# A change to a kernel

A Trainium2 kernel in raw Bass. Each change is traced through the code before it is run; then its result is given, and at the end why.

## The inputs

From the reference program:

~~~python
kernel_name = 'mk_flamingo_gated_d1_seqx_r4_8be621'
~~~

The reference program's inputs, by name, type and shape:

~~~text
x: float32 [16, 128, 512]
ctx_1024: float32 [16, 128, 256]
fside_BxSx2_0: float32 [16, 128, 2]
g_xattn: float32 [1]
g_ffn: float32 [1]
L0_xattn_Wq: float32 [512, 512]
L0_xattn_Wkv: float32 [256, 1024]
L0_xattn_Wout: float32 [512, 512]
L0_xattn_bout: float32 [512]
L0_ffn_gate_w: float32 [16, 512]
L0_ffn_w1: float32 [16, 704, 512]
L0_ffn_w2: float32 [16, 512, 352]
L0_ffn_shared_w1: float32 [1408, 512]
L0_ffn_shared_w2: float32 [512, 704]
~~~

## The kernel

This version passes the check below. Parts that the changes do not touch are left out, as marked.

~~~python
from contextlib import ExitStack
import concourse.bass as bass
from concourse import mybir
F32 = mybir.dt.float32
F32R = mybir.dt.float32r
I32 = mybir.dt.int32
U32 = mybir.dt.uint32
ALU = mybir.AluOpType
ACT = mybir.ActivationFunctionType
AX = mybir.AxisListType
P = 128
BATCHES = 16
D = 512
DC = D // P
CTX = 256
CC = CTX // P
HEADS = 32
HD = D // HEADS
ANG = 8
GROUPS = 8
TOKENS = BATCHES * P
EXPERTS = 16
TOPK = 6
WIDTH = 352
WC = [(0, 128), (128, 128), (256, 96)]
SHARED = 2
BLOCK = 128
SLOTS = 2
CAP = TOKENS + BLOCK
ROWS = EXPERTS * CAP + 2 * BLOCK
BLOCKS = TOKENS * TOPK // BLOCK + EXPERTS
TILES = BLOCKS + BATCHES
STEPS = BLOCKS + SHARED * BATCHES
# ... lines 34 to 73 left out
def need(eng, sem, value):
    if isinstance(value, int) and value <= 0:
        return
    eng.wait_ge(sem, value)
# ... lines 78 to 82 left out
class Chain:
    def __init__(self, eng, sem, per, block):
        self.eng, self.sem, self.per, self.base, self.k = eng, sem, per, block * per, 0
# ... lines 86 to 105 left out
def build(nc, x, ctx_t, pos, wq, wkv, wout, bout, gates, gate_w, w1, w2, cf, out):
# ... lines 107 to 111 left out
    with ExitStack() as whole:
        def sb(stack, name, shape, dt=F32):
            return stack.enter_context(nc.sbuf_tensor(name, shape, dt))
        def twice(stack, raw_name, lo_name, shape):
            with nc.sbuf_tensor(raw_name, shape, F32) as raw:
                pass
            return raw, sb(stack, lo_name, shape, F32R)
        def sem(name):
            return whole.enter_context(nc.semaphore(name))
        bank = [whole.enter_context(nc.psum_tensor(f"bank{i}", [P, 512], F32)) for i in range(8)]
# ... lines 122 to 134 left out
        w_hi_made, w1_made, w2_made = sem("w_hi_made"), sem("w1_made"), sem("w2_made")
# ... lines 136 to 138 left out
        scattered = [sem(f"scattered{j}") for j in range(2)]
# ... lines 140 to 143 left out
        def split_w1(pool, e):
# ... lines 145 to 150 left out
            for d in range(DC):
                pool.wait_ge(w_hi_made, 11 * e + 2 * d + 2)
                for half in range(2):
                    nc.gpsimd.tensor_tensor(w1_lo[d][half][:, s], w1_raw[:, d, halves[half]],
                                            w1_hi[d][half][:, s].bitcast(F32), ALU.subtract).then_inc(w1_made, 1)
        def split_w2(pool, e):
# ... lines 157 to 161 left out
            for c, (_, m) in enumerate(WC):
                nc.gpsimd.tensor_tensor(w2_lo[c][0:m, s], w2_raw[0:m, c, :], w2_hi[c][0:m, s].bitcast(F32),
                                        ALU.subtract).then_inc(w2_made, 1)
        def load_after_split(pool, e):
            pool.wait_ge(w1_made, 8 * e)
            pool.wait_ge(w2_made, 3 * e)
            load_w(nc.gpsimd, e)
        phase_a(nc, sb, sem, bank, const, ident, table, table_dram, table_p, table_in, ends_i, pad_at, pads_out,
                slots_all, y_step, tanh2, scattered, load_w, split_w1, split_w2, load_after_split, twice,
                x, ctx_t, pos, wq, wkv, wout, bout, gates, gate_w, cf, rows, x1_rows, x2_rows)
        phase_b(nc, sb, sem, bank, const, ident, table, table_in, ends_i, pad_at, pads_out, slots_all, y_step, tanh2,
                scattered, split_w1, split_w2, load_after_split, w1_hi, w1_lo, w2_hi, w2_lo, w1_made, w2_made, h_mm, y_mm,
                rows, y_rows, x1_rows, x2_rows, out)
def phase_a(nc, sb, sem, bank, const, ident, table, table_dram, table_p, table_in, ends_i, pad_at, pads_out,
            slots_all, y_step, tanh2, scattered, load_w, split_w1, split_w2, load_after_split, twice,
            x, ctx_t, pos, wq, wkv, wout, bout, gates, gate_w, cf, rows, x1_rows, x2_rows):
    with ExitStack() as st:
# ... lines 179 to 186 left out
        kv_w = [w[:, 2048:4096].rearrange("p (c n) -> p c n", c=CC) for w in (w_hi, w_lo)]
# ... lines 188 to 208 left out
        v_one = two("v_one", [P, HEADS, HD + 1])
# ... lines 210 to 245 left out
        init_done, ones_done = sem("init_done"), sem("ones_done")
# ... lines 247 to 252 left out
        q_mm, k_mm, v_mm = sem("q_mm"), sem("k_mm"), sem("v_mm")
        q_rot, k_rot, q_rope_done, k_rope_done = sem("q_rot"), sem("k_rot"), sem("q_rope_done"), sem("k_rope_done")
        v_done, qt_mm, qt_done, kt_mm, kt_done = (sem(n) for n in ("v_done", "qt_mm", "qt_done", "kt_mm", "kt_done"))
        score_mm, shifted, exp_done, prob_mm, prob_done, pv_mm = (
            sem(n) for n in ("score_mm", "shifted", "exp_done", "prob_mm", "prob_done", "pv_mm"))
# ... lines 258 to 272 left out
        gate_cols, rank_cols = bank[1][:, 0:EXPERTS], bank[1][:, EXPERTS:2 * EXPERTS]
        neg_half, vpos, newt = t("neg_half", [P, 1]), t("vpos", [P, 1]), t("newt", [P, 1])
        newton1, newton2 = sem("newton1"), sem("newton2")
        passed_v, passed_p, passed_sp = sem("passed_v"), sem("passed_p"), sem("passed_sp")
# ... lines 277 to 283 stand in the diff
            return (at(ATTEND), u - back) if u >= back else (at(TAIL), u - back + GROUPS)
        @block.sync
        def _(sp):
            sp.dma_start(x_sb[0][:], x[0]).then_inc(x_in[0], 16)
# ... lines 288 to 292 left out
            def first_pads(experts):
                for e in experts:
                    first = sp.value_load(pad_at[0:1, e:e + 1], min_val=e * CAP, max_val=e * CAP + TOKENS)
                    sp.dma_start(rows[bass.ds(first, P), :], pad_zeros).then_inc(pads_out[0], 16)
            def one_round(at):
                if at(LOAD):
                    b, j, n = at(LOAD)
# ... lines 300 to 312 left out
                if at(PLACE):
# ... lines 314 to 317 left out
                    sp.dma_start(x2_rows[b], row[j][:, 0:D]).then_inc(x2_out[j], 16)
                    if isinstance(b, int) and b == BATCHES - 1:
# ... lines 320 to 323 left out
                        sp.dma_start(table_dram, table_p[0:BLOCKS, :]).then_inc(table_out, 16)
# ... lines 325 to 328 left out
            sp.wait_ge(x1_out, BATCHES * 16)
            for j in range(2):
                sp.wait_ge(x2_out[j], BATCHES // 2 * 16)
        @block.gpsimd
        def _(pool):
            g = nc.gpsimd
            for j in range(2):
                g.memset(v_one[j][:], 1.0).then_inc(ones_done, 1)
# ... lines 337 to 340 left out
            def pairs(out_t, cos, sin, chain, done, b):
# ... lines 342 to 346 left out
                g.tensor_tensor(o[:, :, 1], s[:, :, 0], c[:, :, 1], ALU.add).then_inc(done, 1)
            def rsqrt(stat, y, chain_sem, done, b):
# ... lines 349 to 355 left out
                for k in range(NEWTON):
# ... lines 357 to 360 left out
                    last = g.tensor_tensor(y[:], y[:], newt[:], ALU.mult)
# ... lines 362 to 364 left out
                    else:
                        last.then_inc(done, 1)
                ch.end()
            def scatter(b, j, n):
                waits_apart(pool, passed_p, (slot_done, b + 1), (wrow_done, b + 1))
                for k in range(TOPK):
                    g.indirect_dma_start(rows, bass.IndirectOffsetOnAxis(slots[j][:, k:k + 1], 0), row[j][:], None)\
                        .then_inc(scattered[j], 16)
# ... lines 373 to 378 left out
            def one_round(at):
                if at(PROJECT):
# ... lines 381 to 384 left out
                    pool.wait_ge(k_rot, 2 * (b + 1))
# ... lines 386 to 395 left out
                if at(PLACE):
                    if isinstance(at(PLACE)[0], int) and at(PLACE)[0] == BATCHES - 1:
                        pool.wait_ge(pv_mm, GROUPS * BATCHES)
# ... lines 399 to 404 left out
        def _(act):
# ... lines 406 to 410 left out
            def split_weights(name):
                lo, hi = parts[name]
                act.wait_ge(w_in[name], 16)
                a.activation(w_hi[:, lo:hi], w_raw[:, lo:hi], ACT.Copy).then_inc(w_hi_done, 1)
            def first_work(u):
                if u == 0:
                    split_weights("kv")
                if u == 1:
                    split_weights("o")
                    a.activation(gate_hi[:], gate_raw[:], ACT.Copy).then_inc(w_hi_done, 1)
            def attend(at, u):
                if at(ATTEND):
                    b = at(ATTEND)[0]
                    act.wait_ge(shifted, b * GROUPS + u + 1)
                    a.activation(soft[u % 2][:], soft[u % 2][:], ACT.Exp, scale=SCALE).then_inc(exp_done, 1)
                of, v = earlier(at, u, 1)
                if of:
                    b = of[0]
                    act.wait_ge(prob_mm, b * GROUPS + v + 1)
                    need(act, pv_mm, b * GROUPS + v - 1)
                    a.activation(soft_t[v % 2][:].rearrange("p c n -> p (c n)"), bank[4 + v % 2][:], ACT.Copy)\
                        .then_inc(prob_done, 1)
            def one_round(at):
                for u in range(GROUPS):
                    if at(PROJECT) and u == 0:
                        b = at(PROJECT)[0]
                        act.wait_ge(xt_mm, b + 1)
                        need(act, q_mm, b)
                        a.activation(xt_hi[:].rearrange("p c n -> p (c n)"), bank[0][:], ACT.Copy)\
                            .then_inc(xt_hi_done, 1)
                    if at(TAIL) and u == 3:
# ... lines 442 to 444 left out
                        a.activation(at_hi[:].rearrange("p c n -> p (c n)"), bank[1][:], ACT.Copy)\
                            .then_inc(at_hi_done, 1)
                    if at(PROJECT) and u == 5:
                        b, j, n = at(PROJECT)
                        act.wait_ge(qt_mm, b + 1)
                        need(act, score_mm, (b - 1) * GROUPS)
                        a.activation(q_t[j][:].rearrange("p c n -> p (c n)"), bank[0][:], ACT.Copy)\
# ... lines 452 to 457 stand in the diff
                        a.activation(k_t[j][:, :, 0, :], k4, ACT.Copy, scale=const[:, C_EVEN:C_EVEN + 1])\
# ... lines 459 to 465 stand in the diff
                        need(act, o_mm, b)
                        a.activation(ot[0][:].rearrange("p c n -> p (c n)"), bank[6][:], ACT.Copy)\
                            .then_inc(ot_done[0], 1)
                    if at(TAIL) and u == 1:
                        b = at(TAIL)[0]
                        act.wait_ge(pv_mm, (b + 1) * GROUPS)
                        need(act, o_mm, b)
                        a.activation(ot[1][:].rearrange("p c n -> p (c n)"), bank[7][:], ACT.Copy)\
# ... lines 474 to 487 stand in the diff
                        b, j, n = at(LOAD)
                        act.wait_ge(c_in, 16 * (b + 1))
                        need(act, v_mm, b)
                        need(act, c_lo_done, b)
                        a.activation(c_hi[:], c_raw[:], ACT.Copy).then_inc(c_hi_done, 1)
                    if at(TAIL) and u == 7:
# ... lines 494 to 496 left out
                        a.activation(x2_hi[:].rearrange("p c n -> p (c n)"), bank[1][:], ACT.Copy)\
# ... lines 498 to 503 left out
            rounds(act, BATCHES, DEPTH, PEELED, one_round)
        @block.tensor
        def _(pe):
            def three(dst, lhs, rhs, chunks, lhs_at, rhs_at):
                n = 0
                for c in range(chunks):
                    for l, r in ((0, 0), (0, 1), (1, 0)):
                        last = nc.tensor.matmul(dst, lhs_at(lhs[l], c), rhs_at(rhs[r], c),
                                                start=(n == 0), stop=(n == 3 * chunks - 1))
                        n += 1
                return last
            def four_transposes(dst, src):
                for c in range(DC):
                    last = nc.tensor.transpose(dst[:, c * P:(c + 1) * P], src[:, c * P:(c + 1) * P], ident)
                return last
            xt, ct, at_parts, x2 = (xt_hi, xt_lo), (c_hi, c_lo), (at_hi, at_lo), (x2_hi, x2_lo)
            pe.wait_ge(small_in, 16 * 5)
            pe.wait_ge(ones_done, 2)
            def scores(at, u):
                if at(ATTEND):
                    b, j, n = at(ATTEND)
                    if u == 0:
                        pe.wait_ge(qt_done, b + 1)
                        pe.wait_ge(kt_done, 2 * (b + 1))
                    r = 32 * (u % 4)
                    need(pe, shifted, b * GROUPS + u - 1)
                    for c in range(2):
                        ch = 2 * (u // 4) + c
                        last = nc.tensor.matmul(bank[2 + u % 2][:, c * 2 * P:(c + 1) * 2 * P],
# ... lines 533 to 535 left out
                    last.then_inc(score_mm, 1)
            def probs(at, u):
                of, v = earlier(at, u, 1)
                if of:
                    b = of[0]
                    pe.wait_ge(exp_done, b * GROUPS + v + 1)
                    need(pe, prob_done, b * GROUPS + v - 1)
                    for h in range(4):
                        last = nc.tensor.transpose(bank[4 + v % 2][:, h * P:(h + 1) * P], soft[v % 2][:, h, :], ident)
                    last.then_inc(prob_mm, 1)
            def values(at, u):
                of, v = earlier(at, u, 2)
                if of:
                    b, j, n = of
                    pe.wait_ge(prob_done, b * GROUPS + v + 1)
# ... lines 551 to 556 left out
                    for i in range(4):
                        h = (2 * (v // 4) + i // 2) * 8 + (v % 4) * 2 + i % 2
                        last = nc.tensor.matmul(bank[6 + v // 4][32 * i:32 * i + HD + 1, (v % 4) * P:(v % 4 + 1) * P],
                                                v_one[j][:, h, :], soft_t[v % 2][:, i, :], start=True, stop=True)
                    last.then_inc(pv_mm, 1)
# ... lines 562 to 568 stand in the diff
                        pe.wait_ge(w_lo_done, 1)
                    pe.wait_ge(xt_lo_done, b + 1)
                    three(bank[0][:], xt, q_w, DC, lambda t, c: t[:, c, :], lambda w, c: w[:, c, :]).then_inc(q_mm, 1)
                if u == 2:
                    if isinstance(b, int) and b == 0:
                        pe.wait_ge(w_lo_done, 2)
                    pe.wait_ge(c_lo_done, b + 1)
# ... lines 576 to 593 stand in the diff
                    four_transposes(bank[6 + u // 2], ot[u // 2][:].rearrange("p c n -> p (c n)")).then_inc(ot_mm, 1)
            def transpose_values(b, j, n):
                pe.wait_ge(attn_done, b + 1)
                need(pe, x2_lo_done, b)
                need(pe, gexp_done, b)
                four_transposes(bank[1], attn[:].rearrange("p h d -> p (h d)")).then_inc(at_mm, 1)
            def project_out(b, j, n):
# ... lines 601 to 603 left out
                three(bank[1][:], at_parts, o_w, DC, lambda t, c: t[:, c, :], lambda w, c: w[:, c, :])\
                    .then_inc(o_mm, 1)
            def transpose_row(b, j, n):
                pe.wait_ge(row_done, b + 1)
                need(pe, seen_done, b)
                four_transposes(bank[1], row[j]).then_inc(x2_mm, 1)
            def gate_logits(b, j, n):
# ... lines 611 to 613 left out
                three(gate_cols, x2, (gate_hi, gate_lo), DC, lambda t, c: t[:, c, :], lambda w, c: w[:, c, :])\
# ... lines 615 to 622 left out
            def count():
                pe.wait_ge(seen_done, BATCHES)
                nc.tensor.matmul(rank_cols, const[:, C_ONE:C_ONE + P], seen[:], start=True, stop=True)\
                    .then_inc(count_mm, 1)
            def one_round(at):
                for u in range(GROUPS):
# ... lines 629 to 635 left out
                    if at(PROJECT):
                        project(u, *at(PROJECT))
                    if u != 3:
                        probs(at, u)
                    if at(TAIL):
                        if u == 0:
                            tail(u, *at(TAIL))
                        if u == 7:
# ... lines 644 to 649 stand in the diff
                    if at(TAIL) and u == 3:
                        project_out(*at(TAIL))
                    if at(PLACE) and u == 7 and isinstance(at(PLACE)[0], int) and at(PLACE)[0] == BATCHES - 1:
                        count()
            rounds(pe, BATCHES, DEPTH, PEELED, one_round)
        @block.vector
        def _(dve):
            v = nc.vector
            def first_angles():
                dve.wait_ge(small_in, 16 * 5)
                for p in range(2):
                    o = ang[:, 0, :, 4 * p:4 * p + 4]
                    v.tensor_tensor(o, pos_in[:, :, p:p + 1].to_broadcast([P, BATCHES, 4]),
                                    const[:, None, C_FREQ:C_FREQ + 4].to_broadcast([P, BATCHES, 4]), ALU.mult)\
                        .then_inc(angles, 1)
                dve.wait_ge(angles, 2)
                v.tensor_scalar(ang[:, 1], ang[:, 0], TWO_PI / 4, None, ALU.add).then_inc(angles, 1)
                dve.wait_ge(angles, 3)
                v.tensor_scalar(turn[:], ang[:], 1 / TWO_PI, ROUND, ALU.mult, ALU.add).then_inc(angles, 1)
                dve.wait_ge(angles, 4)
                v.tensor_scalar(turn[:], turn[:], -ROUND, None, ALU.add).then_inc(angles, 1)
                dve.wait_ge(angles, 5)
                v.scalar_tensor_tensor(out=ang[:], in0=turn[:], scalar=-TWO_PI_HI, in1=ang[:], op0=ALU.mult, op1=ALU.add)\
                    .then_inc(angles, 1)
                dve.wait_ge(angles, 6)
                v.scalar_tensor_tensor(out=turn[:], in0=turn[:], scalar=-(TWO_PI - TWO_PI_HI), in1=ang[:],
                                       op0=ALU.mult, op1=ALU.add).then_inc(angles, 1)
# ... lines 677 to 681 left out
            def first_work(at, u):
# ... lines 683 to 689 left out
                if at(PROJECT) and at(PROJECT)[0] == 0:
# ... lines 691 to 693 left out
                    if u == 2:
                        for k in range(2):
                            v.memset(bank[6 + k][:], 0.0).then_inc(psum_zeros, 1)
                if at(PROJECT) and at(PROJECT)[0] == 1:
# ... lines 698 to 702 left out
            def rotate(src, cos_o, sin_o, b, done):
                s4 = src.rearrange("p (h a c) -> p h a c", h=HEADS, c=2)
                for k, dst in ((1, cos_o), (0, sin_o)):
                    one = sincos[:, k, bass.ds(b, 1), :].rearrange("p o a -> p (o a)")
                    last = v.tensor_tensor(dst[:].rearrange("p (h a c) -> p h a c", h=HEADS, c=2), s4,
                                           one[:, None, :, None].to_broadcast([P, HEADS, ANG, 2]), ALU.mult)
                    last.then_inc(done, 1)
            def load(u, b, j, n):
                if u == 2:
                    dve.wait_ge(x_in[j], 16 * (n + 1))
                    v.bn_stats(stats[:], x_sb[j][:]).then_inc(stats1_done, 1)
                    waits_apart(dve, passed_v, (stats1_done, b + 1), (xn_done, b))
                    v.bn_aggr(mean1[:], stats[:]).then_inc(var1, 1)
                if u == 5:
                    dve.wait_ge(c_hi_done, b + 1)
                    need(dve, v_mm, b)
                    v.tensor_tensor(c_lo[:], c_raw[:], c_hi[:].bitcast(F32), ALU.subtract).then_inc(c_lo_done, 1)
                if u == 6:
                    dve.wait_ge(var1, b + 1)
                    dve.wait_ge(rstd1_done, b + 1)
                    need(dve, xt_mm, b)
                    v.tensor_scalar(xn[:], x_sb[j][:], mean1[:, 0:1], rstd1[:, 0:1], ALU.subtract, ALU.mult)\
                        .then_inc(xn_done, 1)
            def project(u, b, j, n):
                if u == 0:
                    dve.wait_ge(xt_hi_done, b + 1)
                    need(dve, q_mm, b)
                    v.tensor_tensor(xt_lo[:].rearrange("p c n -> p (c n)"), bank[0][:],
                                    xt_hi[:].rearrange("p c n -> p (c n)").bitcast(F32), ALU.subtract)\
                        .then_inc(xt_lo_done, 1)
                if u == 1:
                    dve.wait_ge(q_mm, b + 1)
                    need(dve, qt_mm, b)
                    rotate(bank[0][:], q_cos, q_sin, b, q_rot)
                if u == 2:
                    dve.wait_ge(k_mm, b + 1)
                    need(dve, kt_mm, b)
                    rotate(bank[0][:], k_cos, k_sin, b, k_rot)
            def attend(u, b, j, n):
                dve.wait_ge(score_mm, b * GROUPS + u + 1)
                s3 = bank[2 + u % 2][:].rearrange("p (h n) -> p h n", h=4)
                v.tensor_reduce(smax[u % 2][:], s3, AX.X, ALU.max).then_inc(smax_done, 1)
                dve.wait_ge(smax_done, b * GROUPS + u + 1)
                need(dve, prob_mm, b * GROUPS + u - 1)
                v.tensor_tensor(soft[u % 2][:], s3, smax[u % 2][:, :, None].to_broadcast([P, 4, P]), ALU.subtract)\
                    .then_inc(shifted, 1)
# ... lines 749 to 755 left out
            def tail(u, b, j, n, ch):
                if u in (0, 2):
# ... lines 758 to 763 left out
                    for c in range(2):
                        src, scale = (w.rearrange("p (v a c e) -> p v a c e", v=4, a=2, c=2)[:, :, c]
                                      for w in (bank[6 + k][:], rsum[:, 16 * k:16 * k + 16]))
                        last = v.tensor_tensor(
# ... lines 768 to 771 left out
                        else:
                            last.then_inc(attn_done if k else half_read, 1)
# ... lines 774 to 782 left out
            def residual(b, j, n, ch):
# ... lines 784 to 786 left out
                v.scalar_tensor_tensor(out=x1[:], in0=proj, scalar=tanh2[:, 0:1], in1=x_res[:],
                                       op0=ALU.mult, op1=ALU.add).then_inc(x1_done, 1)
# ... lines 789 to 793 left out
            def gate(u, b, j, n, ch):
# ... lines 795 to 804 left out
                if u == 5:
# ... lines 806 to 820 left out
                    v.tensor_reduce(mask[:], pick[:].rearrange("p k e -> p e k"), AX.X, ALU.add).then_inc(mask_done, 1)
# ... lines 822 to 825 left out
            def place(b, j, n):
# ... lines 827 to 830 left out
                v.tensor_tensor(seen[:], seen[:], mask[:], ALU.add).then_inc(seen_done, 1)
# ... lines 832 to 841 left out
            def block_table():
                last = [0]
                def link(ins):
                    last[0] += 1
                    ins.then_inc(table_chain, 1)
                    dve.wait_ge(table_chain, last[0])
                dve.wait_ge(count_mm, 1)
                link(v.tensor_copy(cnt[:], rank_cols))
                v.tensor_tensor(pad_at[:], cnt[:], const[:, C_CAP:C_CAP + EXPERTS], ALU.add).then_inc(pads_done, 1)
# ... lines 851 to 907 left out
            rounds(dve, BATCHES, DEPTH, PEELED, one_round)
def phase_b(nc, sb, sem, bank, const, ident, table, table_in, ends_i, pad_at, pads_out, slots_all, y_step, tanh2,
            scattered, split_w1, split_w2, load_after_split, w1_hi, w1_lo, w2_hi, w2_lo, w1_made, w2_made, h_mm, y_mm,
            rows, y_rows, x1_rows, x2_rows, out):
    with ExitStack() as st:
        def two(name, shape, dt=F32):
            return [sb(st, f"{name}{j}", shape, dt) for j in range(2)]
        xr = two("xr", [P, ROW])
        pad_row = sb(st, "pad_row", [P, ROW])
# ... lines 917 to 920 left out
        y = two("y", [P, D])
        x1_t, gath = two("x1_t", [P, D]), two("gath", [P, TOPK, D])
        tree, comb, o_t = sb(st, "tree", [P, 3, D]), two("comb", [P, D]), two("o_t", [P, D])
        past, y_slots = sb(st, "past_ce", [P, BATCHES * 8]), sb(st, "y_slots", [P, BATCHES * 8], U32)
# ... lines 925 to 930 left out
        x_mm, x_hi_done, x_lo_done, meta_done = (sem(n) for n in ("x_mm", "xe_hi_done", "xe_lo_done", "meta_done"))
        silu_done, act_done, a_mm, a_hi_done, a_lo_done, y_done = (
            sem(n) for n in ("silu_done", "act_done", "a_mm", "a_hi_done", "a_lo_done", "y_done"))
        pad_zero, act_zero, tree_chain, comb_done = sem("pad_zero"), sem("act_zero"), sem("tree_chain"), sem("comb_done")
# ... lines 935 to 940 stand in the diff
            def static(i):
                return lambda d: (i + d, (i + d) % 2, (i + d) // 2)
            def looped(k, r):
                return lambda d: (2 * k + (r + d), (r + d) % 2, k + (r + d) // 2)
            for i in range(0, LOOP_FROM):
                one_step(i, static(i))
            with eng.Fori(LOOP_FROM // 2, LOOP_TO // 2) as k:
                for r in range(2):
# ... lines 949 to 954 stand in the diff
            return i is None or (0 <= i + d < STEPS and (i + d < BLOCKS or (i + d - BLOCKS) % SHARED == 0))
        def ends_tile(i, d):
            return i is None or (0 <= i + d < STEPS and (i + d < BLOCKS or (i + d - BLOCKS) % SHARED == SHARED - 1))
        def live(i, d):
            return i is None or 0 <= i + d < STEPS
        def routed(i, d):
            return i is None or i + d < BLOCKS
        def tile(i, at, d):
            if i is None or i + d < BLOCKS:
                return at(d)
            t = tile_of(i + d)
            return t, t % 2, t // 2
        @block.sync
        def _(sp):
            def pads(experts):
                for e in experts:
                    first = sp.value_load(pad_at[0:1, e:e + 1], min_val=e * CAP, max_val=e * CAP + TOKENS)
                    sp.dma_start(rows[bass.ds(first, P), :], pad_row[:]).then_inc(pads_out[e // 4], 16)
            def first_row(g):
                return sp.value_load(table[0:1, bass.ds(g * T_N + T_ROW, 1)], min_val=0, max_val=ROWS - BLOCK)
            def load(t, j, n):
                if isinstance(t, int) and t >= BLOCKS:
                    sp.wait_ge(x_mm, t - 1)
                    sp.dma_start(xr[j][:, 0:D], x2_rows[t - BLOCKS]).then_inc(x_in[j], 16)
                    return
                first = first_row(t)
                waits_apart(sp, passed, (x_mm, t - 1), (meta_done, t - 1))
                sp.dma_start(xr[j][:], rows[bass.ds(first, P), :]).then_inc(x_in[j], 16)
            def store(t, j, n):
                waits_apart(sp, passed, (y_done, t + 1))
# ... lines 985 to 989 left out
            for k in range(2):
                sp.wait_ge(scattered[k], 16 * TOPK * BATCHES // 2)
# ... lines 992 to 998 left out
            def one_step(i, at):
                if i == 0:
                    load(2, 0, 1)
                if i is not None and i < 3:
# ... lines 1003 to 1008 left out
                if live(i, -2) and routed(i, -2):
                    store(*at(-2))
                if i is None or starts_tile(i, 1):
                    t, j, n = tile(i, at, 1)
                    if not isinstance(t, int):
                        load(*at(3))
                    elif t + 2 < TILES:
# ... lines 1016 to 1023 stand in the diff
            for j in range(2):
# ... lines 1025 to 1030 stand in the diff
            def find_rows_of_y():
                for n, e in enumerate(range(EXPERTS - 1, 0, -1)):
                    need(pool, slot_chain, 2 * n)
                    nc.gpsimd.tensor_scalar(past[:], slots_all[:], float(e * CAP), y_step[:, e - 1:e],
                                            ALU.is_ge, ALU.mult).then_inc(slot_chain, 1)
                    pool.wait_ge(slot_chain, 2 * n + 1)
                    nc.gpsimd.tensor_tensor(slots_all[:], slots_all[:], past[:], ALU.add).then_inc(slot_chain, 1)
                pool.wait_ge(slot_chain, 2 * (EXPERTS - 1))
                nc.gpsimd.tensor_copy(y_slots[:], slots_all[:]).then_inc(slot_chain, 1)
            for e in range(2, EXPERTS + SHARED):
                if e == 4:
                    find_rows_of_y()
                last = BLOCKS if e == EXPERTS + SHARED - 1 else \
                    pool.value_load(ends_i[0:1, e - 2:e - 1], min_val=1, max_val=BLOCKS)
                waits_apart(pool, passed_pool, (h_mm, last))
                split_w1(pool, e)
                waits_apart(pool, passed_pool, (y_mm, last))
                split_w2(pool, e)
                if e + 1 < EXPERTS + SHARED:
                    load_after_split(pool, e + 1)
            pool.wait_ge(slot_chain, 2 * EXPERTS - 1)
            for j in range(2):
                pool.wait_ge(y_out[j], 16 * BLOCKS // 2)
            for b in range(BATCHES):
                need(pool, comb_done, b - 1)
                for k in range(TOPK):
# ... lines 1057 to 1060 left out
        def _(act_e):
            a = nc.scalar
            def y_out_of_psum(t, j, n):
                act_e.wait_ge(y_mm, t + 1)
                need(act_e, y_out[j], 16 * n)
                a.activation(y[j][:], y_bank[:], ACT.Copy).then_inc(y_done, 1)
            def x_high(t, j, n, before):
                act_e.wait_ge(x_mm, t + 1)
                need(act_e, h_mm, before)
                a.activation(x_hi[j][:].rearrange("p c n -> p (c n)"), x_bank[:], ACT.Copy).then_inc(x_hi_done, 1)
# ... lines 1071 to 1079 left out
            def one_step(i, at):
# ... lines 1081 to 1084 left out
                if starts_tile(i, 1):
# ... lines 1086 to 1088 left out
                    else:
                        before = BLOCKS + SHARED * (t - 1 - BLOCKS)
# ... lines 1091 to 1096 left out
        @block.tensor
        def _(pe):
            def transpose_x(t, j, n):
                pe.wait_ge(x_in[j], 16 * (n + 1))
                need(pe, x_lo_done, t)
                for c in range(DC):
                    last = nc.tensor.transpose(x_bank[:, c * P:(c + 1) * P], xr[j][:, c * P:(c + 1) * P], ident)
                last.then_inc(x_mm, 1)
            w1_reg, w2_reg = pe.alloc_register("w1_columns"), pe.alloc_register("w2_columns")
            def next_w1(i, at):
                if live(i, 0) and routed(i, 0):
                    pe.reg_load(w1_reg, table[0:1, bass.ds(at(0)[0] * T_N + T_W1, 1)])
            def next_w2(i, at):
                if live(i, -1) and routed(i, -1):
                    pe.reg_load(w2_reg, table[0:1, bass.ds(at(-1)[0] * T_N + T_W2, 1)])
            def up(i, at):
                g, j, n = at(0)
                t, jt, nt = tile(i, at, 0)
                if routed(i, 0):
                    cols = bass.ds(pe.snap(w1_reg, min_val=0, max_val=WIDTH), WIDTH)
# ... lines 1117 to 1123 stand in the diff
                    for xx, w in ((x_hi, w1_hi), (x_hi, w1_lo), (x_lo, w1_hi)):
                        for half, to in enumerate((g_bank, u_bank)):
                            last = nc.tensor.matmul(to[:, 0:WIDTH], xx[jt][:, d, :], w[d][half][:, cols],
                                                    start=(d == 0 and xx is x_hi and w is w1_hi),
                                                    stop=(d == DC - 1 and xx is x_lo))
                    if d == 1:
                        next_w2(i, at)
                last.then_inc(h_mm, 1)
            def transpose_act(g, j, n):
                pe.wait_ge(act_done, g + 1)
                need(pe, a_lo_done, g)
                for c in range(3):
                    last = nc.tensor.transpose(a_bank[:, c * P:(c + 1) * P], act[j][:, c * P:(c + 1) * P], ident)
                last.then_inc(a_mm, 1)
            def down(i, at):
                g, j, n = at(-2)
                t, jt, nt = tile(i, at, -2)
                if routed(i, -2):
                    cols = bass.ds(pe.snap(w2_reg, min_val=0, max_val=D), D)
                    first = final = True
# ... lines 1144 to 1157 stand in the diff
                        next_w1(i, at)
                last.then_inc(y_mm, 1)
            pe.wait_ge(table_in, 16)
            def one_step(i, at):
# ... lines 1162 to 1174 left out
        @block.vector
        def _(dve):
            v = nc.vector
            def meta(t, j, n):
                e = dve.value_load(table[0:1, bass.ds(t * T_N + T_EXPERT, 1)], min_val=0, max_val=EXPERTS - 1)
                waits_apart(dve, passed_dve, (act_done, t - 1), (w1_made, 8 * (e + 1)))
# ... lines 1181 to 1192 left out
            def gated(i, at):
                g, j, n = at(0)
                scale = row_w[j][:, 0:1] if routed(i, 0) else tanh2[:, 1:2]
                if routed(i, 0):
                    e = dve.value_load(table[0:1, bass.ds(g * T_N + T_EXPERT, 1)], min_val=0, max_val=EXPERTS - 1)
                    waits_apart(dve, passed_dve, (w2_made, 3 * (e + 1)), (meta_done, g + 1))
# ... lines 1199 to 1202 left out
            def combine(b):
                j, links = b % 2, 3 * b
                dve.wait_ge(gathered[j], 16 * TOPK * (b // 2 + 1))
                dve.wait_ge(x1_in[j], 16 * (b // 2 + 1))
                v.tensor_tensor(tree[:], gath[j][:, 0:3, :], gath[j][:, 3:6, :], ALU.add).then_inc(tree_chain, 1)
                dve.wait_ge(tree_chain, links + 1)
                v.tensor_tensor(tree[:, 0, :], tree[:, 0, :], tree[:, 1, :], ALU.add).then_inc(tree_chain, 1)
                v.tensor_tensor(tree[:, 2, :], tree[:, 2, :], x1_t[j][:], ALU.add).then_inc(tree_chain, 1)
                dve.wait_ge(tree_chain, links + 3)
                v.tensor_tensor(comb[j][:], tree[:, 0, :], tree[:, 2, :], ALU.add).then_inc(comb_done, 1)
            def finish(b):
                j = b % 2
# ... lines 1215 to 1226 stand in the diff
                if starts_tile(i, 1):
                    if routed(i, 1):
                        meta(*at(1))
                    x_low(*tile(i, at, 1))
                if live(i, -1):
# ... lines 1232 to 1239 stand in the diff
    import concourse.bacc as bacc
    from concourse.bass_utils import run_bass_kernel_spmd
    def arr(name):
        return np.asarray(inputs[name])
# ... lines 1244 to 1246 left out
    s1 = arr("L0_ffn_shared_w1").reshape(2, SHARED, WIDTH, D).transpose(1, 0, 2, 3).reshape(SHARED, 2 * WIDTH, D)
# ... lines 1248 to 1250 left out
    s2 = arr("L0_ffn_shared_w2").reshape(D, SHARED, WIDTH).transpose(1, 0, 2)
    w2t = np.concatenate([w2, s2]).transpose(0, 2, 1)
    w2p = np.zeros((w2t.shape[0], 3 * P, D), w2t.dtype)
    w2p[:, :WIDTH] = w2t
    arrays = {
        "x": arr("x"),
        "ctx_t": np.ascontiguousarray(arr("ctx_1024").transpose(0, 2, 1).reshape(BATCHES, CC, P, P).transpose(0, 2, 1, 3)),
# ... lines 1258 to 1261 left out
        "bout": np.ascontiguousarray(np.broadcast_to(arr("L0_xattn_bout"), (P, D))),
# ... lines 1263 to 1275 left out
~~~

## The check

Each version is built for the chip and then run in the instruction-level simulator with its race detector on. The run must end, and the outputs must be finite and agree with the reference within bounds. A version can fail by a data race, a semaphore race, a deadlock, NaN or inf, wrong values, a read of memory that it has not written, or a refusal by the build. The simulator fills memory that was never written with NaN and refuses most reads of bytes that still belong to an earlier tile.

## Change 1, to the kernel above

~~~diff
--- before.py
+++ after.py
@@ -277,7 +277,7 @@
         ot_done, half_read = [sem(f"ot_done{k}") for k in range(2)], sem("half_read")
         ot_mm, psum_zeros = sem("ot_mm"), sem("psum_zeros")
         TAIL_STEPS, GATE_STEPS = 6, 7
-        block = st.enter_context(nc.Block())
+        block = st.enter_context(nc.Block(no_gpsimd_drain=True))
         LOAD, PROJECT, ATTEND, TAIL, PLACE = range(5)
         DEPTH, PEELED = 5, 6
         def earlier(at, u, back):
@@ -452,6 +452,14 @@
                             .then_inc(qt_done, 1)
                     if at(PROJECT) and u == 7:
                         b, j, n = at(PROJECT)
+                        act.wait_ge(v_mm, b + 1)
+                        need(act, pv_mm, (b - 1) * GROUPS)
+                        act.wait_ge(ones_done, 2)
+                        a.activation(v_one[j][:, :, 0:HD], bank[0][:].rearrange("p (h d) -> p h d", h=HEADS),
+                                     ACT.Copy).then_inc(v_done, 1)
+                    attend(at, u)
+                    if at(PROJECT) and u == 5:
+                        b, j, n = at(PROJECT)
                         act.wait_ge(kt_mm, b + 1)
                         need(act, score_mm, (b - 1) * GROUPS)
                         k4 = bank[0][:].rearrange("p (c n) -> p c n", c=DC)
@@ -459,7 +467,6 @@
                             .then_inc(kt_done, 1)
                         a.activation(k_t[j][:, :, 1, :], k4, ACT.Copy, scale=const[:, C_ODD:C_ODD + 1])\
                             .then_inc(kt_done, 1)
-                    attend(at, u)
                     if at(ATTEND) and u == 5:
                         b = at(ATTEND)[0]
                         act.wait_ge(pv_mm, b * GROUPS + 4)
@@ -474,14 +481,6 @@
                             .then_inc(ot_done[1], 1)
                     if at(PROJECT) and isinstance(at(PROJECT)[0], int) and at(PROJECT)[0] == 0:
                         first_work(u)
-                    if at(PROJECT):
-                        b, j, n = at(PROJECT)
-                        if u == 3:
-                            act.wait_ge(v_mm, b + 1)
-                            need(act, pv_mm, (b - 1) * GROUPS)
-                            act.wait_ge(ones_done, 2)
-                            a.activation(v_one[j][:, :, 0:HD], bank[0][:].rearrange("p (h d) -> p h d", h=HEADS),
-                                         ACT.Copy).then_inc(v_done, 1)
                     if at(LOAD) and isinstance(at(LOAD)[0], int) and at(LOAD)[0] == 0 and u == 5:
                         split_weights("q")
                     if at(LOAD) and u == 4:
@@ -562,7 +561,7 @@
             def project(u, b, j, n):
                 if u == 0:
                     pe.wait_ge(xn_done, b + 1)
-                    need(pe, kt_done, 2 * b)
+                    need(pe, v_done, b)
                     four_transposes(bank[0], xn).then_inc(xt_mm, 1)
                 if u == 1:
                     if isinstance(b, int) and b == 0:
@@ -576,18 +575,19 @@
                     pe.wait_ge(q_rot, 2 * (b + 1))
                     three(bank[0][:], ct, kv_w, CC, lambda t, c: t[:, c, :], lambda w, c: w[:, c, 0:D])\
                         .then_inc(k_mm, 1)
-                if u == 3:
-                    pe.wait_ge(k_rot, 2 * (b + 1))
-                    three(bank[0][:], ct, kv_w, CC, lambda t, c: t[:, c, :], lambda w, c: w[:, c, D:2 * D])\
-                        .then_inc(v_mm, 1)
                 if u == 4:
                     pe.wait_ge(q_rope_done, b + 1)
-                    pe.wait_ge(v_done, b + 1)
+                    pe.wait_ge(k_rot, 2 * (b + 1))
                     four_transposes(bank[0], q_rope).then_inc(qt_mm, 1)
-                if u == 6:
+            def project_late(u, b, j, n):
+                if u == 5:
                     pe.wait_ge(k_rope_done, b + 1)
                     pe.wait_ge(qt_done, b + 1)
                     four_transposes(bank[0], k_rope).then_inc(kt_mm, 1)
+                if u == 6:
+                    pe.wait_ge(kt_done, 2 * (b + 1))
+                    three(bank[0][:], ct, kv_w, CC, lambda t, c: t[:, c, :], lambda w, c: w[:, c, D:2 * D])\
+                        .then_inc(v_mm, 1)
             def tail(u, b, j, n):
                 if u in (0, 2):
                     pe.wait_ge(ot_done[u // 2], b + 1)
@@ -644,6 +644,8 @@
                             transpose_row(*at(TAIL))
                     if at(PLACE) and u == 1:
                         gate_logits(*at(PLACE))
+                    if at(PROJECT):
+                        project_late(u, *at(PROJECT))
                     if at(PLACE) and u == 6:
                         rank(at(PLACE)[0])
                     values(at, u)
@@ -935,6 +937,7 @@
         slot_chain = sem("slot_chain")
         passed, passed_pool, passed_dve = sem("passed"), sem("passed_pool"), sem("passed_dve")
         x_bank, g_bank, u_bank, a_bank, y_bank = bank[0:5]
+        y_banks = (bank[5], bank[4])
         block = st.enter_context(nc.Block())
         LOOP_FROM, LOOP_TO = 4, BLOCKS - 4
         def steps(eng, one_step):
@@ -949,6 +952,7 @@
                     one_step(None, looped(k, r))
             for i in range(LOOP_TO, STEPS + 2):
                 one_step(i, static(i))
+        finish_at = {min(BLOCKS + SHARED * (b + 1) + 2, STEPS + 1): b for b in range(BATCHES)}
         def tile_of(i):
             return i if i < BLOCKS else BLOCKS + (i - BLOCKS) // SHARED
         def starts_tile(i, d):
@@ -1016,8 +1020,8 @@
                         load(t + 2, j, n + 1)
                 if i is not None and i >= BLOCKS - 2 and (i - BLOCKS) % 2 == 0 and (i - BLOCKS) // 2 + 1 < BATCHES:
                     load_x1((i - BLOCKS) // 2 + 1)
-                if i is not None and i - 3 >= BLOCKS and ends_tile(i, -2):
-                    b = tile_of(i - 2) - BLOCKS
+                if i is not None and i in finish_at:
+                    b = finish_at[i]
                     sp.wait_ge(y_done, BLOCKS + b + 1)
                     sp.dma_start(out[b], o_t[b % 2][:]).then_inc(o_out[b % 2], 16)
             steps(sp, one_step)
@@ -1025,6 +1029,8 @@
                 sp.wait_ge(o_out[j], 16 * BATCHES // 2)
         @block.gpsimd
         def _(pool):
+            for k in range(2):
+                pool.wait_ge(scattered[k], 16 * TOPK * BATCHES // 2)
             nc.gpsimd.memset(pad_row[:], 0.0).then_inc(pad_zero, 1)
             for j in range(2):
                 nc.gpsimd.memset(act[j][:], 0.0).then_inc(act_zero, 1)
@@ -1117,7 +1123,8 @@
                 else:
                     s = (i - BLOCKS) % SHARED
                     cols = slice(s * WIDTH, (s + 1) * WIDTH)
-                    pe.wait_ge(w1_made, 8 * (EXPERTS + s + 1))
+                    if t == BLOCKS:
+                        pe.wait_ge(w1_made, 8 * (EXPERTS + s + 1))
                 pe.wait_ge(x_lo_done, t + 1)
                 need(pe, act_done, g)
                 for d in range(DC):
@@ -1144,14 +1151,18 @@
                 else:
                     s = (i - 2 - BLOCKS) % SHARED
                     cols = slice(s * D, (s + 1) * D)
-                    pe.wait_ge(w2_made, 3 * (EXPERTS + s + 1))
+                    if t == BLOCKS:
+                        pe.wait_ge(w2_made, 3 * (EXPERTS + s + 1))
                     first, final = s == 0, s == SHARED - 1
                 pe.wait_ge(a_lo_done, g + 1)
-                if first:
+                if routed(i, -2):
                     need(pe, y_done, t)
+                elif first:
+                    need(pe, y_done, t - 1)
+                to = y_bank if routed(i, -2) else y_banks[(t - BLOCKS) % 2]
                 for c, (_, m) in enumerate(WC):
                     for k, (l, w) in enumerate(((a_hi, w2_hi), (a_hi, w2_lo), (a_lo, w2_hi))):
-                        last = nc.tensor.matmul(y_bank[:], l[j][0:m, c, :], w[c][0:m, cols],
+                        last = nc.tensor.matmul(to[:], l[j][0:m, c, :], w[c][0:m, cols],
                                                 start=(first and c == 0 and k == 0),
                                                 stop=(final and c == 2 and k == 2))
                     if c == 0:
@@ -1215,12 +1226,12 @@
                 dve.wait_ge(y_mm, BLOCKS + SHARED * (b + 1))
                 dve.wait_ge(comb_done, b + 1)
                 need(dve, o_out[j], 16 * (b // 2))
-                v.tensor_tensor(o_t[j][:], y_bank[:], comb[j][:], ALU.add).then_inc(y_done, 1)
+                v.tensor_tensor(o_t[j][:], y_banks[j][:], comb[j][:], ALU.add).then_inc(y_done, 1)
             dve.wait_ge(table_in, 16)
             dve.wait_ge(act_zero, 2)
             def one_step(i, at):
-                if i is not None and i - 3 >= BLOCKS and ends_tile(i, -2):
-                    finish(tile_of(i - 2) - BLOCKS)
+                if i is not None and i in finish_at:
+                    finish(finish_at[i])
                 if i == 0:
                     meta(0, 0, 0)
                     x_low(0, 0, 0)
@@ -1232,8 +1243,8 @@
                     a_low(*at(-1))
                 if live(i, 0):
                     gated(i, at)
-                if i is not None and i - 2 >= BLOCKS and (i - 2 - BLOCKS) % SHARED == 0:
-                    combine((i - 2 - BLOCKS) // SHARED)
+                if i is not None and i + 1 in finish_at:
+                    combine(finish_at[i + 1])
             steps(dve, one_step)
 def kernel(**inputs):
     import numpy as np
~~~

### Trace

1. The hunks, in the diff's order.
 - Phase A's Block gets `no_gpsimd_drain=True`.
 - ACT: the copy of `bank[0]` to `v_one` moves from u == 3 to u == 7, ahead of `attend`. The two `k_t` copies move from u == 7 ahead of `attend` to u == 5 after it. The old v block goes.
 - PE `project`: u == 0 waits `v_done` instead of `kt_done`. The v matmuls leave u == 3. The q transpose at u == 4 waits `k_rot` instead of `v_done`. A new `project_late` does the k transpose at u == 5 and the v matmuls at u == 6.
 - PE `one_round` calls `project_late` after `probs` and before `values`.
 - Phase B: `y_banks = (bank[5], bank[4])`, a `finish_at` table for SP and DVE, and a Pool wait on `scattered` before the memsets. The `w1_made` and `w2_made` waits apply only for `t == BLOCKS`. `down` picks its bank by tile, `finish` reads `y_banks[j]`, and `combine` moves to the step before `finish`.

2. Block flag. The Pool's last phase A work is the indirect scatters that read `slots` and `row`. Phase B reuses that stack's space with `pad_row` and `act`. Could the memsets overwrite a scatter's source? The added lines `pool.wait_ge(scattered[k], 16 * TOPK * BATCHES // 2)` wait for 16·6·8 = 768 on each of two semaphores, which is every scatter's full increment. The Trainium skill's DMA page says the full count means that the data landed, so this closes for the DMAs. Earlier Pool arithmetic fed later phase A stages through semaphores.

3. Bank 0 chain for one batch in the new order: xt transpose, q matmuls, k matmuls, q transpose, k transpose, v matmuls.
 - q after xt: the matmuls wait `xt_lo_done`, which follows DVE's read of bank 0, and DVE itself waited `xt_hi_done`.
 - k after q: `pe.wait_ge(q_rot, 2 * (b + 1))`.
 - q transpose after k: `pe.wait_ge(k_rot, 2 * (b + 1))`, new here, covers both DVE reads.
 - k transpose after the q transpose: `pe.wait_ge(qt_done, b + 1)`.
 - v after the k transpose: `pe.wait_ge(kt_done, 2 * (b + 1))` covers both ACT reads.
 - Next xt after v: `need(pe, v_done, b)`.
 Every reuse of the bank is ordered, so no PSUM collision arises here.

4. `v_one[j]` written at u == 7. Its readers are `values`, two steps behind ATTEND, so the last two fall in the next round. The write waits `need(act, pv_mm, (b - 1) * GROUPS)`, that is, values of batch b − 2, the previous owner of slot j, are finished. `ones_done` >= 2 is kept. Does PE see the new write before reading it? PE's next `project(0)` waits `v_done >= b + 1` for the following batch, and that comes before the first `values` of this one. For the last batch no such project follows, and the head of `values`, lines 551 to 556, is left out, so that point stays open.

5. Progress between PE and ACT at u = 5 and 6, first with PROJECT and ATTEND alone. ACT at u = 5 copies q (`qt_mm` from PE u = 4), runs `attend(5)` (exp 5, then the copy for v = 4), then waits `kt_mm`. PE at u = 5 runs `probs` for v = 4, which needs exp 4 from ACT u = 4, then the k transpose, which needs `qt_done` from ACT u = 5. PE at u = 6 runs `probs` for v = 5, which needs exp 5, issued ahead of the k copies. No cycle among these.

6. ACT's other work in the same round must be set against the later v matmuls. Which ACT lines wait on `v_mm`? Two: the moved v copy at u == 7, and the LOAD step:
 `if at(LOAD) and u == 4:` ... `act.wait_ge(c_in, 16 * (b + 1))`, `need(act, v_mm, b)`, `need(act, c_lo_done, b)`, then the copy into `c_hi[:]`.
 The diff leaves u == 4 there. That wait protects `c_hi`, which the v matmuls read through `ct`. The question is which round produces `v_mm` = b.

7. The lag between LOAD and PROJECT. `rounds` is left out, but printed lines fix the lag. If PROJECT b shared a round with LOAD b, PE's `project(0)` would wait `xn_done >= b + 1`, which DVE produces in `load` at u == 6. DVE's own `project(0)` would be waiting in that round at u = 0 for `xt_hi_done`, which follows from that transpose, and the passing version would hang. So the lag is at least one round. If it were two, LOAD b at u == 4 would wait for `v_mm` of batch b − 1, whose PROJECT comes one round later on PE, while ACT could not reach that round's xt copy; the passing version would hang again. The lag is exactly one: the round with LOAD 1 has PROJECT 0. `earlier`, which carries ATTEND's tail into TAIL, agrees.

8. Run that round after the change, with LOAD b = 1 and PROJECT b = 0.
 - ACT u = 0: copies xt, waiting `xt_mm >= 1`; passes. `first_work` splits kv, then o at u = 1.
 - ACT u = 4: `need(act, v_mm, 1)`. `v_mm` is 0, so ACT stops.
 - PE u = 0, 1, 2: xt transpose, q, k. PE u = 4: `q_rope_done >= 1` and `k_rot >= 2`, from Pool and DVE, then the q transpose raises `qt_mm` to 1.
 - PE u = 5: the k transpose waits `pe.wait_ge(qt_done, b + 1)`, that is 1. `qt_done` is incremented only by ACT's u == 5 copy, behind ACT's stopped u == 4 wait.
 - PE u = 6: the v matmuls that would raise `v_mm` to 1 stand behind that wait and behind `kt_done >= 2`, also from ACT u = 5.
 The cycle is ACT(u = 4) → `v_mm` → PE(u = 6) → PE(u = 5) → `qt_done` → ACT(u = 5) → ACT(u = 4).

9. Can anything open the cycle? `v_mm` has one producer in the changed code, `project_late` at u == 6. The Trainium skill's PSUM page calls ScalarE's queue strict FIFO, so the u == 5 copy cannot pass a waiting instruction. `need` skips only integers <= 0, so LOAD 0 passes and LOAD 1 does not. Before the change PE did v at u == 3 on `k_rot` alone, from DVE, so ACT's wait at u = 4 was met without any later ACT work. The cycle is new.

10. Phase B, briefly. `y_banks[0]` is bank 5, unused by the five phase B names. `y_banks[1]` is bank 4, the routed bank. Tile BLOCKS waits `y_done >= BLOCKS - 1`, and tile BLOCKS + 1 waits `y_done >= BLOCKS`, so ACT's last routed read precedes the first write of bank 4. With `t == BLOCKS` both s = 0 and s = 1 still wait for their weights on an in-order queue. `finish_at` for b = 0 is BLOCKS + 4 and for b = 15 is STEPS + 1, all distinct. Later tiles wait `y_done >= t - 1`, which `finish` two tiles earlier supplies. Nothing here is reached first.

11. Forecast: the cycle of step 8 lies in the second round, uses only printed waits and is independent of timing. The open point of step 4 would come later. The run is expected to stop with ACT waiting on `v_mm` and PE on `qt_done`.

Verdict before the run: it deadlocks (chance of passing: 3 in 100).

### Result

The version deadlocked.

~~~text
DeadlockException: Deadlock detected!
simulate(): machine quiescent with 25 timeline(s) still parked — deadlock:
  Core 0: ACT waits for PE, PE waits for ACT.
  The program has branches, so an instruction said to be still to come may never run.
  Core 0: ACT is stuck at I-1137 (EventSemapho
~~~

## Trying a fix

Step 8 found this cycle. The message's ACT and PE are its two sides: ACT waits for `v_mm`, PE for `qt_done`. The message is cut at I-1137, before any semaphore. The `c_hi` copy must follow the moved v matmuls; step 4's open `v_done` order is closed too.

~~~diff
--- before.py
+++ after.py
@@ -458,4 +458,10 @@
                         a.activation(v_one[j][:, :, 0:HD], bank[0][:].rearrange("p (h d) -> p h d", h=HEADS),
                                      ACT.Copy).then_inc(v_done, 1)
+                    if at(LOAD) and u == 7:
+                        b, j, n = at(LOAD)
+                        act.wait_ge(c_in, 16 * (b + 1))
+                        need(act, v_mm, b)
+                        need(act, c_lo_done, b)
+                        a.activation(c_hi[:], c_raw[:], ACT.Copy).then_inc(c_hi_done, 1)
                     attend(at, u)
                     if at(PROJECT) and u == 5:
@@ -484,10 +490,4 @@
                     if at(LOAD) and isinstance(at(LOAD)[0], int) and at(LOAD)[0] == 0 and u == 5:
                         split_weights("q")
-                    if at(LOAD) and u == 4:
-                        b, j, n = at(LOAD)
-                        act.wait_ge(c_in, 16 * (b + 1))
-                        need(act, v_mm, b)
-                        need(act, c_lo_done, b)
-                        a.activation(c_hi[:], c_raw[:], ACT.Copy).then_inc(c_hi_done, 1)
                     if at(TAIL) and u == 7:
                         b = at(TAIL)[0]
@@ -525,4 +525,5 @@
                         pe.wait_ge(qt_done, b + 1)
                         pe.wait_ge(kt_done, 2 * (b + 1))
+                        pe.wait_ge(v_done, b + 1)
                     r = 32 * (u % 4)
                     need(pe, shifted, b * GROUPS + u - 1)
@@ -716,5 +717,5 @@
                     waits_apart(dve, passed_v, (stats1_done, b + 1), (xn_done, b))
                     v.bn_aggr(mean1[:], stats[:]).then_inc(var1, 1)
-                if u == 5:
+                if u == 7:
                     dve.wait_ge(c_hi_done, b + 1)
                     need(dve, v_mm, b)
~~~

At u == 7 ACT has already waited for this round's `v_mm`, so the `c_hi` copy adds no cycle. It stands ahead of `attend`, and DVE's `c_lo` also moves to u == 7, so DVE still supplies `shifted` for u = 5 and 6. PE reads `c_lo` only in the next round. The risks are the left-out DVE call of `load` at u == 7, SP's reload of `c_raw`, and a phase B fault that the deadlock hid. Chance of passing: 77 in 100.

The patched version passed the check.

The run confirms that the deadlock is gone in the simulator; the patched version was not run on a chip. The two moves cure the cycle and give up the earlier `c_hi` and `c_lo` steps. The added `v_done` wait in `scores` is no part of that cure and was not tested alone. It could equally stand in `values`, ahead of the first read of `v_one`. That DVE calls `load` at u == 7 was a guess at left-out lines.

## Why change 1 failed

The rule comes from the code: a wait must not stand ahead of work on its own engine that the wait's producer needs. Before the change PE issued the v matmuls at `u == 3` on `k_rot`, with no later ACT work, and that protected the LOAD wait. A chip would hang too: the Trainium skill calls ScalarE's queue strict FIFO and lists unsatisfiable waits as a cause of hangs.

The trace in hindsight. The forecast of the trace was right. Step 8 decided it, with step 7's lag of one and step 9's single producer. Step 6 followed ACT's `v_mm` wait and left out DVE's at `u == 5`, `need(dve, v_mm, b)`, in the branch that the repair also moved. Step 2's sentence on earlier Pool arithmetic and its claim about the Pool's last work rest on left-out lines. Step 7's exclusion of a lag of zero also assumes that DVE's `one_round`, which is left out, runs `project` at u = 0 ahead of `load` at u = 6. Step 4's last-batch order of the `v_one` write was not open: the printed `prob_done` wait in `values` is met by an ACT copy issued after the `v_one` copy and so covers it; the wait in `scores` only repeats that order. Step 10's phase B hunks passed unedited, in the simulator only.

To carry over. When a matmul group moves later in a software-pipelined round, find each wait on its semaphore in every engine, including waits for the previous batch, and check that none stands ahead of work on that engine which the moved group now depends on.
